# A change to a kernel

A Trainium2 kernel in raw Bass. Each change is traced through the code before it is run; then its result is given, and at the end why.

## The inputs

The reference program's inputs, by name, type and shape:

~~~text
x: float32 [16, 256, 256]
ctx_1024: float32 [16, 256, 256]
L0_xattn_igate_kernel: float32 [768, 8]
L0_xattn_igate_bias: float32 [8]
L0_xattn_fgate_kernel: float32 [768, 8]
L0_xattn_fgate_bias: float32 [8]
L0_xattn_outnorm_weight: float32 [8, 32]
L0_ffn_w12: float32 [8, 1024, 256]
L0_ffn_w3: float32 [8, 256, 512]
L0_ffn_gate_w: float32 [8, 256]
~~~

## The kernel

This version passes the check below. Parts that the changes do not touch are left out, as marked.

~~~python
from contextlib import ExitStack
import numpy as np
import concourse.bass as bass
from concourse import mybir
ALU = mybir.AluOpType
ACT = mybir.ActivationFunctionType
AX = mybir.AxisListType
F32 = mybir.dt.float32
F32R = mybir.dt.float32r
BF16 = mybir.dt.bfloat16
I32 = mybir.dt.int32
U32 = mybir.dt.uint32
P = 128
B, S, E = 16, 256, 256
NH, DH = 8, 32
NE, HID = 8, 512
TOPK = 2
NC = S // P
NK = E // P
HG = P // DH
NG = NH // HG
DV = DH + 1
N = B * S
NT = N // P
TILES = (N * TOPK + NE * (P - 1)) // P
ROWS = N + P
ROW = E + NE
KH = HID // P
NX = 4
NI = 4
KS = float(DH) ** -0.5
LN_EPS, HEAD_EPS, NORM_EPS = 1e-5, 1e-6, 1e-6
PARTS = 3
MASKED = -1e30
def wait(eng, sem, value):
    if isinstance(value, int) and value <= 0:
        return
    eng.wait_ge(sem, value)
class Steps:
    def __init__(self, eng, sem, base):
        self.eng, self.sem, self.base, self.n = eng, sem, base, 0
    def then(self, ins):
        ins.then_inc(self.sem, 1)
        self.n += 1
        self.eng.wait_ge(self.sem, self.base + self.n)
def build(nc, x, ctx, ctxv, ctxT, gkq, gkk, gkv, ibias, fbias, onw, w12T, w3T, gateT, ident, identb,
          maskT, trib, marks, iota, nums, out):
    qT_dram = nc.dram_tensor("qT_scratch", (B, P, NG, S), F32).ap()
    gate_dram = nc.dram_tensor("gate_scratch", (B, 2 * NH, S), F32).ap()
    negM_dram = nc.dram_tensor("negM_scratch", (PARTS, B * NH, S), BF16).ap()
    g_dram = nc.dram_tensor("g_scratch", (B, PARTS, NH, S), BF16).ap()
    table = nc.dram_tensor("token_table", (ROWS, ROW), F32).ap()
# ... lines 53 to 58 left out
    with ExitStack() as stack:
        def sb(name, shape, dt=F32, on=None):
            return (on or stack).enter_context(nc.sbuf_tensor(name, shape, dt))
        def sem(name):
            return stack.enter_context(nc.semaphore(name))
        bank = [stack.enter_context(nc.psum_tensor(f"bank{i}", [P, 512], F32)) for i in range(8)]
# ... lines 65 to 81 left out
        KT = [sb(f"kt{i}", [P, NG, S], on=early) for i in range(2)]
        KVB = [sb(f"kvb{i}", [P, NG, HG, DV], on=early) for i in range(2)]
        RM = [sb(f"rm{i}", [PARTS * (NH + 1), NH, S], BF16, on=early) for i in range(2)]
        LG = [sb(f"lg{i}", [PARTS * (NH + 1), S], BF16, on=early) for i in range(2)]
        QBD = [sb(f"qbd{i}", [P, NG, HG, S], on=early) for i in range(2)]
# ... lines 87 to 110 left out
        QTB = [sb(f"qtb{i}", [P, NG, P], on=m) for i in range(2)]
        KN = [sb(f"kn{i}", [P, E], on=m) for i in range(2)]
        AUG = [sb(f"aug{i}", [P, NC, NH, DV], on=m) for i in range(2)]
        VW = [sb(f"vw{i}", [P, NH, DV], on=m) for i in range(2)]
        D = [sb(f"d{i}", [P, HG * P], on=m) for i in range(2)]
        C = [sb(f"c{i}", [P, HG * P], on=m) for i in range(2)]
        X = [sb(f"x3_{i}", [P, NC, NH, DH], on=m) for i in range(2)]
        TOT = [sb(f"tot{i}", [P, NC * NH, DV], on=m) for i in range(2)]
# ... lines 119 to 132 left out
        SCN = NT * NE
        def rt(name, w, dt=F32):
            return sb(name, [P, w], dt, on=r)
# ... lines 136 to 144 left out
        OHP = [rt(f"ohp{i}", NI * P, BF16) for i in range(4)]
        OHJ = [rt(f"ohj{i}", NI * TILES) for i in range(4)]
        OHN = [rt(f"ohn{i}", NI * 2 * TILES, BF16) for i in range(4)]
# ... lines 148 to 150 left out
        XG = [sb(f"xg{i}", [P, ROW], on=f) for i in range(NX)]
        XH = [sb(f"xh{i}", [P, NK, P], F32R, on=f) for i in range(2)]
        XL = [sb(f"xl{i}", [P, NK, P], F32R, on=f) for i in range(2)]
        SG = [sb(f"sg{i}", [P, HID], on=f) for i in range(2)]
        HD = [sb(f"hd{i}", [P, HID], on=f) for i in range(2)]
        HTH = [sb(f"hth{i}", [P, KH, P], F32R, on=f) for i in range(2)]
        HTL = [sb(f"htl{i}", [P, KH, P], F32R, on=f) for i in range(2)]
        W3H = [sb(f"w3h{i}", [P, KH * E], F32R, on=f) for i in range(2)]
        W3L = [sb(f"w3l{i}", [P, KH * E], F32R, on=f) for i in range(2)]
        YS = [sb(f"ys{i}", [P, E], on=f) for i in range(2)]
        PC = [sb(f"pc{i}", [P, 1], on=f) for i in range(NX)]
        IXG = [sb(f"ixg{i}", [P, 1], U32, on=f) for i in range(NX)]
        IXS = [sb(f"ixs{i}", [P, 1], U32, on=f) for i in range(2)]
        f.close()
        def sems(*names):
            return tuple(sem(n) for n in names)
        def two(name):
            return [sem(f"{name}_{i}") for i in range(2)]
# ... lines 169 to 204 left out
        def gating(eng, step, peeled=4):
            for b in range(peeled):
                step(b, b % 4)
            with eng.Fori(peeled // 4, B // 4) as it:
                for x in range(4):
                    step(it * 4 + x, x)
            for b in range(B, B + 2):
                step(b, b % 4)
        def mixing(eng, step):
            for b in range(4):
                step(b, b % 2)
            with eng.Fori(2, B // 2) as it:
                step(it * 2, 0)
                step(it * 2 + 1, 1)
            for b in range(B, B + 3):
                step(b, b % 2)
        def has(b, back):
            return not isinstance(b, int) or 0 <= b - back < B
        def inversion(eng, step):
            steps = TOPK * NT // NI
            for m in range(4):
                step(m, m)
            with eng.Fori(1, steps // 4 - 1) as it:
                for i in range(4):
                    step(it * 4 + i, i)
            for m in range(steps - 4, steps):
                step(m, m % 4)
        def expert_tiles(eng, step):
            for j in range(NX):
                step(j, j)
            with eng.Fori(1, TILES // NX) as it:
                for x in range(NX):
                    step(it * NX + x, x)
            for x in range(NX):
                step(TILES // NX * NX + x, x)
        def stages(j):
            if not isinstance(j, int):
                return True, True, True
            return j < TILES, j + 1 < TILES, j >= 1
        N_CONST, N_LATE = 4, 13
        PIECES0, PIECES2 = (0, 2), tuple(range(4, B, 2))
        W0 = len(PIECES0)
        W1 = W0 + B
        W2 = W1 + len(PIECES2)
        IN0, IN1 = 16 * W0 // 2, 16 * (W0 + B // 2) // 2
        K1 = 2 * NC
        LOADS3 = 1 + HG + 2
        LOADSV = 3
        def loaded(b, i, n):
            return 16 * n * ((b - i) // 2 + 1) if isinstance(b, int) else (b - i) * (8 * n) + 16 * n
        def three_parts(eng, ops, src, k, counter):
            for q in range(PARTS):
                ops.tensor_copy(parts[:, k, q, :], src[:]).then_inc(counter, 1)
                if q + 1 < PARTS:
                    eng.wait_ge(counter, 2 * q + 1)
                    ops.tensor_tensor(rest[:, k, q, :], src[:], parts[:, k, q, :], ALU.subtract).then_inc(counter, 1)
                    eng.wait_ge(counter, 2 * q + 2)
                    src = rest[:, k, q, :]
# ... lines 263 to 268 left out
            for dst, src in ((gq, gkq), (gk, gkk), (gv, gkv)):
                sp.dma_start(dst[:], src.rearrange("p (k g) -> p k g", k=NK)).then_inc(consts_in, 16)
            def later_constants():
                for dst, src in ((ib, ibias), (fb, fbias), (id_b, identb), (mask4, maskT), (io, iota), (numbers, nums)):
                    sp.dma_start(dst[:], src).then_inc(late_consts, 16)
                sp.dma_start(gate_w[:], gateT.rearrange("p (k g) -> p k g", k=NK)).then_inc(late_consts, 16)
                sp.dma_start(tri[:], trib.rearrange("p (a q) -> p a q", a=2)).then_inc(late_consts, 16)
                sp.dma_start(onwb[:], onw.rearrange("p (h d) -> p h d", h=NH)).then_inc(late_consts, 16)
                for i in range(2):
                    sp.dma_start(LG[i][0:PARTS, :], marks[0:PARTS, 0:S]).then_inc(late_consts, 16)
                    sp.dma_start(RM[i][PARTS:PARTS * (NH + 1), :, :],
                                 marks[PARTS:PARTS * (NH + 1), :].rearrange("q (h s) -> q h s", h=NH)
                                 ).then_inc(late_consts, 16)
                sp.wait_ge(zero_rows, 1)
                sp.dma_start(table[N:ROWS, :], zrow[:]).then_inc(zero_out, 16)
                sp.dma_start(out[N:ROWS, :], zrow[:, 0:E]).then_inc(zero_out, 16)
            def stage1(b, x):
                old, o = b - 5, 1 - x % 2
                if has(b, 0) and (not isinstance(b, int) or b >= 2):
                    wait(sp, q_ready, b - 3)
                    sp.dma_start(X1[x][:], x_t[b]).then_inc(x1_in[x], 16)
                if has(b, 5):
                    sp.wait_ge(qT_ready, old + 1)
                    sp.dma_start(qT_dram[old], QT1[o][:]).then_inc(qT_out[o], 16)
                if has(b, 1):
                    y = (x + 3) % 4
                    wait(sp, gates_psum, b - 4)
                    sp.dma_start(CT1[y][:], ctxT_t[b - 1]).then_inc(ct1_in[y], 16)
                if isinstance(b, int) and b == 3:
                    later_constants()
                if has(b, 5):
                    sp.wait_ge(gates_ready, old + 1)
                    sp.dma_start(gate_dram[old], GS1[o][:]).then_inc(gate_out[o], 16)
            gating(sp, stage1, peeled=8)
            for b in range(B + 2, B + 5):
                stage1(b, b % 4)
            for i in range(2):
                sp.wait_ge(gate_out[i], 16 * (B // 2))
            for k, dst in enumerate((gi, gf)):
                sp.dma_start(dst[:], gate_dram[:, k * NH:(k + 1) * NH, :]).then_inc(pair_in, 16)
            def load_scores(b, i):
                sp.dma_start(KT[i][:], ctxT_t[b]).then_inc(in3[i], 16)
                for j in range(HG):
                    sp.dma_start(QBD[i][j * DH:(j + 1) * DH, :, j, :],
                                 qT_dram[b, j * DH:(j + 1) * DH]).then_inc(in3[i], 16)
            for i in range(2):
                sp.wait_ge(qT_out[i], 16 * (B // 2))
            sp.wait_ge(zeroed, 1)
            load_scores(0, 0)
            load_scores(1, 1)
            for q in range(PARTS):
                sp.wait_ge(g_parts, q + 1)
                sp.dma_start(g_dram[:, q], parts[:, 1, q, :]).then_inc(parts_out, 16)
            sp.wait_ge(m_parts, 2 * PARTS - 1)
            sp.dma_start(negM_dram.rearrange("a q s -> q a s"), parts[:, 0]).then_inc(parts_out, 16)
            sp.wait_ge(parts_out, 16 * (1 + PARTS))
            sp.wait_ge(zero_out, 32)
            sp.wait_ge(cols_ready, 1)
            def store(b, i):
                sp.wait_ge(x2n_ready, b + 1)
                sp.dma_start(out_t[b], X[i][:].rearrange("p c h d -> p c (h d)")).then_inc(x_out[i], 16)
                sp.dma_start(table_t[b], X2N[i][:]).then_inc(row_out[i], 16)
            def step(b, i):
                o = 1 - i
                if has(b, 0):
                    wait(sp, s_ready, 2 * NG * (b - 1))
                    sp.dma_start(LG[i][PARTS:, :], g_dram[b].rearrange("q h s -> (q h) s")).then_inc(in3[i], 16)
                    sp.dma_start(RM[i][0:PARTS, :, :],
                                 negM_dram[:, bass.ds(b * NH, NH), :]).then_inc(in3[i], 16)
                    if not isinstance(b, int) or b >= 2:
                        load_scores(b, i)
                if has(b, 2):
                    wait(sp, x_out[i], 8 * (b - 2 - i))
                    sp.dma_start(X[i][:].rearrange("p c h d -> p c (h d)"), x_t[b - 2]).then_inc(inx[i], 16)
                if has(b, 0):
                    wait(sp, inter_ready, b - 1)
                    sp.dma_start(AUG[i][:].rearrange("p c h d -> p c (h d)"), ctxv_t[b]).then_inc(inv3[i], 16)
                    sp.dma_start(KN[i][:], ctx_t[b, :, 0, :]).then_inc(inv3[i], 16)
                    sp.dma_start(QTB[i][:], qT_dram[b, :, :, P:S]).then_inc(inv3[i], 16)
                if has(b, 3):
                    store(b - 3, o)
            mixing(sp, step)
            for i in range(2):
                sp.wait_ge(x_out[i], 16 * (B // 2))
                sp.wait_ge(row_out[i], 16 * (B // 2))
            sp.wait_ge(score_ready, B)
            sp.wait_ge(w_lo, W2 + B)
            for e in range(NE):
                sp.dma_start(w3[:, e], w3T[:, e * KH * E:(e + 1) * KH * E].rearrange(
                    "p (k d) -> p k d", k=KH)).then_inc(w3_in, 16)
            sp.wait_ge(probs_ready, 1)
            sp.dma_start(table[0:N, E:ROW].rearrange("(t p) e -> p t e", p=P),
                         pw[:].rearrange("p (t e) -> p t e", e=NE)).then_inc(probs_out, 16)
            sp.wait_ge(w3_in, 16 * NE)
            sp.wait_ge(probs_out, 16)
        @block.scalar
        def _(act):
            def power(out_, log_, in_, column, counter, n, ready):
                nc.scalar.activation(log_, in_, ACT.Ln, bias=eps[:, column:column + 1]).then_inc(counter, 1)
                act.wait_ge(counter, n)
                nc.scalar.activation(out_, log_, ACT.Exp, scale=-0.5).then_inc(ready, 1)
            def high(piece, i, count, steps=1, arrived=wst_in):
                act.wait_ge(arrived[i], count)
                nc.scalar.copy(w12h[:].rearrange("p e k h -> p (e k h)")[:, bass.ds(piece * HID, HID)],
                               wst[i][:]).then_inc(w_hi, steps)
            def stage1(b, x):
                i, o = x % 2, 1 - x % 2
                if has(b, 0):
                    act.wait_ge(ln1_steps, K1 * (b + 1))
                    power(rs1[x][:], lnv1[x][:], mv1[x][:, :, 1], 0, ln1_log, b + 1, ln1_rstd)
                if has(b, 1):
                    a_ = b - 1
                    act.wait_ge(qT_psum, a_ + 1)
                    wait(act, gates_psum, a_ - 1)
                    wait(act, qT_out[o], 8 * (a_ - o))
                    nc.scalar.copy(QT1[o][:].rearrange("p k s -> p (k s)"), bank[o][:]).then_inc(qT_ready, 1)
                if has(b, 2):
                    a_ = b - 2
                    act.wait_ge(gates_psum, a_ + 1)
                    wait(act, gate_out[i], 8 * (a_ - i))
                    nc.scalar.copy(GS1[i][:], bank[2 + i][0:2 * NH, 0:S]).then_inc(gates_ready, 1)
                if x % 2 and has(b, 2):
                    old = (x - 2) % 4
                    high(b - 2, old // 2, IN0 + 4 * (b - 2 - old) + 16, steps=2)
            nc.scalar.preload_act_table_set("natural_log_exp_and_others")
            for n, piece in enumerate(PIECES0):
                high(piece, n, 16)
            act.wait_ge(eps_set, 1)
            gating(act, stage1)
            def load2(n):
                act.wait_ge(w_lo, W1 - 2 + 2 * n if n < 2 else W1 + n - 1)
                at = PIECES2[n] * HID
                act.dma_start(wst[n % 2][:], w12T[:, at:at + HID]).then_inc(wst2_in[n % 2], 16)
            def pieces2(lo, hi):
                for n in range(lo, hi):
                    high(PIECES2[n], n % 2, 16 * (n // 2 + 1), arrived=wst2_in)
                    if n + 2 < len(PIECES2):
                        load2(n + 2)
            load2(0)
            load2(1)
            pieces2(0, 2)
            act.wait_ge(pair_in, 32)
            nc.scalar.activation(fa[:], gf[:], ACT.Abs, bias=fb[:, 0:1]).then_inc(abs_ready, 1)
            act.wait_ge(abs_ready, 1)
            nc.scalar.activation(fe[:], fa[:], ACT.Exp, scale=-1.0).then_inc(pair_act, 1)
            act.wait_ge(pair_act, 1)
            nc.scalar.activation(fl[:], fe[:], ACT.Ln, bias=1.0).then_inc(log_ready, 1)
            for q in range(PARTS):
                act.wait_ge(g_rest, q + 1)
                src = g[:] if q == 0 else rest[:, 1, q - 1, :]
                nc.scalar.copy(parts[:, 1, q, :], src).then_inc(g_parts, 1)
            act.wait_ge(g_ready, 1)
            nc.scalar.activation(dcol[:, 0, :], g[:, 0:P], ACT.Exp, bias=negM[:, P - 1:P])
            nc.scalar.activation(dcol[:, 1, :], negM[:, P:S], ACT.Exp, bias=M[:, P - 1:P])
            nc.scalar.activation(dcol[:, 2:4, :].rearrange("p a s -> p (a s)"), mx[:], ACT.Exp,
                                 scale=-1.0).then_inc(dcol_ready, 1)
            pieces2(2, len(PIECES2))
            def step(b, i):
                o = 1 - i
                if has(b, 1):
                    act.wait_ge(pv_group, 2 * NG * (b - 1) + NG)
                    wait(act, x2_ready, b - 2)
                    nc.scalar.copy(TOT[o][:, 0:NH, :].rearrange("p h d -> p (h d)"),
                                   bank[4][:, 0:NH * DV]).then_inc(o0_taken, 1)
                def weights(n):
                    if has(b, 0):
                        k = b * 2 * NG + n
                        act.wait_ge(e_ready, k + 1)
                        wait(act, c_ready, k - 1)
                        nc.scalar.activation(D[n % 2][:], bank[n % 2][:], ACT.Exp).then_inc(d_ready, 1)
                weights(0)
                weights(1)
                if has(b, 0):
                    act.wait_ge(kv_psum, b + 1)
                    wait(act, inter_ready, b - 1)
                    for j in range(HG):
                        lo, hi = j * DH, (j + 1) * DH
                        kv = bank[6][lo:hi, 0:NG * HG * DV].rearrange("p (n j d) -> p n j d", n=NG, j=HG)
                        nc.scalar.mul(KVB[i][lo:hi, :, j, :], kv[:, :, j, :], KS).then_inc(kvb_ready, 1)
                weights(2)
                if has(b, 1):
                    act.wait_ge(cen_ready, b)
                    wait(act, row_out[o], 8 * (b - 1 - o))
                    wait(act, x2t_psum, b - 2)
                    nc.scalar.activation(X2N[o][:].rearrange("p c (h d) -> p (c h) d", h=NH),
                                         TOT[o][:, :, 0:DH], ACT.Square).then_inc(sq_ready, 1)
                if has(b, 3):
                    act.wait_ge(x2t_psum, b - 2)
                    wait(act, score_psum, b - 3)
                    nc.scalar.copy(X2T[:].rearrange("p k s -> p (k s)"), bank[7][:]).then_inc(x2t_ready, 1)
                weights(3)
                if has(b, 2):
                    act.wait_ge(late_steps, 2 * NC * (b - 1))
                    power(rs3[:], lnv3[:], mv3[:, :, 1], 0, var3_log, b - 1, rstd3)
                if has(b, 1):
                    act.wait_ge(z_ready, b)
                    power(zp[:], lnz[:], z2[:], 1, z_log, b, zpow_ready)
                if has(b, 0):
                    high(b + B, i, IN1 + 8 * (b - i) + 16)
            mixing(act, step)
            act.wait_ge(r_diff, 1)
            nc.scalar.activation(ex[:], first[:], ACT.Exp).then_inc(r_exp, 1)
            def expert(j, x):
                i, o = x % 2, 1 - x % 2
                up, ahead, down = stages(j)
                if up:
                    act.wait_ge(up_ready, 2 * j + 1)
                    wait(act, hd_ready, j - 1)
                    nc.scalar.activation(SG[i][:], bank[2 * i][:], ACT.Silu).then_inc(sg_ready, 1)
                if down:
                    act.wait_ge(ht_psum, j)
                    wait(act, y_psum, j - 2)
                    nc.scalar.copy(HTH[o][:].rearrange("p k s -> p (k s)"), bank[5][:]).then_inc(hth_ready, 1)
                if ahead:
                    act.wait_ge(xt_psum, j + 2)
                    wait(act, up_ready, 2 * j)
                    nc.scalar.copy(XH[o][:].rearrange("p k s -> p (k s)"), bank[4][:, 0:E]).then_inc(xh_ready, 1)
                if up:
                    e = act.value_load(etab[0:1, bass.ds(j, 1)], min_val=0, max_val=NE - 1)
                    wait(act, y_psum, j - 1)
                    nc.scalar.copy(W3H[i][:], w3[:, bass.ds(e, 1)].rearrange("p a k d -> p (a k d)")
                                   ).then_inc(w3h_ready, 1)
                if ahead:
                    weigh(j + 1, (x + 1) % NX)
            def weigh(j, x):
                act.wait_ge(xg_in[x], (16 // NX) * (j - x) + 16)
                wait(act, ys_ready, j - NX + 1)
                e = act.value_load(etab[0:1, bass.ds(j, 1)], min_val=0, max_val=NE - 1)
                nc.scalar.copy(PC[x][:], XG[x][:, bass.ds(e + E, 1)]).then_inc(pc_ready, 1)
            act.wait_ge(tables, 1)
            act.wait_ge(w3_in, 16 * NE)
            act.wait_ge(xt_psum, 1)
            nc.scalar.copy(XH[0][:].rearrange("p k s -> p (k s)"), bank[4][:, 0:E]).then_inc(xh_ready, 1)
            weigh(0, 0)
            expert_tiles(act, expert)
        @block.vector
        def _(dve):
            v = nc.vector
            v.memset(zeros[:], 0.0).then_inc(pair_dve, 1)
            v.memset(eps[:, 0:1], LN_EPS)
            v.memset(eps[:, 1:2], HEAD_EPS).then_inc(eps_set, 1)
            v.memset(zrow[:], 0.0).then_inc(zero_rows, 1)
            dve.wait_ge(consts_in, 16 * N_CONST)
            v.tensor_tensor(gc[:], gk[:], gv[:], ALU.add).then_inc(gc_ready, 1)
            def statistics(counter, b, rows_, st_, mv_):
                for c in range(NC):
                    v.bn_stats(st_[:, c, :], rows_[:, c]).then_inc(counter, 1)
                dve.wait_ge(counter, K1 * b + NC)
                dve.sem_inc(dve_carrier, 1)
                for c in range(NC):
                    v.bn_aggr(mv_[:, c, :], st_[:, c, :]).then_inc(counter, 1)
            def stage1(b, x):
                if has(b, 0):
                    dve.wait_ge(x1_in[x], 4 * (b - x) + 16)
                    statistics(ln1_steps, b, X1[x], st1[x], mv1[x])
                if has(b, 1):
                    a_, y, o = b - 1, (x - 1) % 4, 1 - x % 2
                    dve.wait_ge(ln1_rstd, a_ + 1)
                    wait(dve, qT_psum, a_ - 1)
                    for c in range(NC):
                        ins = v.tensor_scalar(Q1[o][:, c, :], X1[y][:, c, :], mv1[y][:, c, 0:1],
                                              rs1[y][:, c:c + 1], ALU.subtract, ALU.mult)
                    ins.then_inc(q_ready, 1)
            gating(dve, stage1)
            for i in range(2):
                v.memset(QBD[i][:], 0.0)
                ins = v.memset(KVB[i][:], 0.0)
            ins.then_inc(zeroed, 1)
            dve.wait_ge(late_consts, 16 * N_LATE)
            st = Steps(dve, pair_dve, 1)
            dve.wait_ge(pair_in, 32)
            dve.wait_ge(pair_dve, 1)
            st.then(v.tensor_scalar(fm[:], gf[:], fb[:, 0:1], 0.0, ALU.add, ALU.min))
            dve.wait_ge(log_ready, 1)
            st.then(v.tensor_tensor(lsg[:], fm[:], fl[:], ALU.subtract))
            st.then(v.tensor_tensor_scan(cs[:], lsg[:], zeros[:], 0.0, ALU.add, ALU.add))
            st.then(v.scalar_tensor_tensor(g[:], gi[:], ib[:, 0:1], cs[:], ALU.add, ALU.subtract))
            dve.sem_inc(g_there, 1)
            st.then(v.tensor_tensor_scan(M[:], g[:], g[:], -3.0e38, ALU.max, ALU.max))
            st.then(v.tensor_scalar(negM[:], M[:], -1.0, None, ALU.mult))
            v.tensor_tensor(mx[:], cs[:], M[:], ALU.add).then_inc(g_ready, 1)
            three_parts(dve, v, negM, 0, m_parts)
            dve.wait_ge(cols_psum, 1)
            v.tensor_copy(cols[:].rearrange("p a q -> p (a q)"), bank[0][:]).then_inc(cols_ready, 1)
            routing = Steps(dve, r_steps, 0)
            EARLY = NC * (B - 1)
            def te(t):
                return t[:].rearrange("p (t e) -> p t e", e=NE)
            def top2(lo, hi):
                cut = slice(lo, hi)
                io_e = io[:, 0:NE].unsqueeze(1).broadcast_to([P, hi - lo, NE])
                def over_e(t):
                    return t[:, cut].unsqueeze(2).broadcast_to([P, hi - lo, NE])
                def argmax(src, best, onehot):
                    routing.then(v.tensor_reduce(best[:, cut], src, AX.X, ALU.max))
                    routing.then(v.tensor_tensor(te(ta)[:, cut], src, over_e(best), ALU.is_equal))
                    routing.then(v.scalar_tensor_tensor(te(tb)[:, cut], te(ta)[:, cut], float(-NE), io_e,
                                                   ALU.mult, ALU.add))
                    routing.then(v.tensor_reduce(first[:, cut], te(tb)[:, cut], AX.X, ALU.min))
                    routing.then(v.tensor_tensor(te(onehot)[:, cut], te(tb)[:, cut], over_e(first), ALU.is_equal))
# ... lines 569 to 573 left out
            def heads(t):
                return t[:].unsqueeze(2).broadcast_to([P, NC * NH, DH])
# ... lines 576 to 581 left out
                def combine(n):
                    if main:
                        k = b * 2 * NG + n
                        dve.wait_ge(s_ready, k + 1)
                        dve.wait_ge(d_ready, k + 1)
                        wait(dve, pv_group, k - 1)
                        v.scalar_tensor_tensor(C[n % 2][:], bank[2 + n % 2][:], KS, D[n % 2][:],
                                               ALU.mult, ALU.mult).then_inc(c_ready, 1)
# ... lines 590 to 645 left out
                    assert st.n == K3, st.n
                if isinstance(b, int) and b == B + 2:
                    dve.wait_ge(score_ready, B - 1)
                    dve.wait_ge(inter_ready, B)
                    top2(0, EARLY)
                if has(b, 3):
                    dve.wait_ge(score_psum, b - 2)
                    v.tensor_copy(scores[:, bass.ds((b - 3) * NC, NC), :],
                                  bank[6][:, NH * DV:NH * DV + NC * NE].rearrange("p (c e) -> p c e", c=NC)
                                  ).then_inc(score_ready, 1)
            mixing(dve, step)
            st = routing
            def over_all(t):
                return t[:].unsqueeze(2).broadcast_to([P, NT, NE])
            def probabilities():
                v.tensor_tensor(first[:], m2[:], m1[:], ALU.subtract).then_inc(r_diff, 1)
                dve.wait_ge(r_exp, 1)
                st.then(v.tensor_scalar(den2[:], ex[:], 1.0, None, ALU.add))
                st.then(v.reciprocal(p1[:], den2[:]))
                st.then(v.tensor_tensor(p2[:], ex[:], p1[:], ALU.mult))
                st.then(v.tensor_tensor(te(ta), te(oh1), over_all(p1), ALU.mult))
                st.then(v.tensor_tensor(te(tb), te(oh2), over_all(p2), ALU.mult))
                v.tensor_tensor(pw[:], ta[:], tb[:], ALU.add).then_inc(probs_ready, 1)
            def tile_experts():
                st.then(v.tensor_tensor(later[:].rearrange("p (t e) -> p t e", e=NE - 1),
                                        io[:, 0:TILES].unsqueeze(2).broadcast_to([P, TILES, NE - 1]),
                                        base[:, 1:NE].unsqueeze(1).broadcast_to([P, TILES, NE - 1]), ALU.is_ge))
                st.then(v.tensor_reduce(count[:], later[:].rearrange("p (t e) -> p t e", e=NE - 1), AX.X, ALU.add))
                st.then(v.tensor_copy(etab[:], count[:]))
            v.memset(zer[:], 0.0)
            dve.wait_ge(score_ready, B)
            for i in range(2):
                dve.wait_ge(x_out[i], 16 * (B // 2))
                dve.wait_ge(row_out[i], 16 * (B // 2))
            top2(EARLY, NT)
            v.tensor_tensor(abf[:], oh1[:], oh2[:], ALU.add).then_inc(r_ones, 1)
            dve.wait_ge(r_counts, 1)
            rank = bank[0][:, 0:SCN]
            tot = bank[0][:, SCN:2 * SCN]
            for e in range(NE):
                ins = v.tensor_tensor_scan(te(cum)[:, :, e], tot.rearrange("p (t e) -> p t e", e=NE)[:, :, e], zer[:],
                                           0.0, ALU.add, ALU.add)
            st.then(ins)
            st.then(v.tensor_scalar(nei[:], te(cum)[:, NT - 1, :], float(P - 1), None, ALU.add))
            st.then(v.tensor_scalar(neb[:], nei[:], 7, None, ALU.arith_shift_right))
            st.then(v.tensor_copy(nef[:], neb[:]))
            st.then(v.memset(base[:, 0:1], 0.0))
            st.then(v.tensor_tensor_scan(base[:, 1:], nef[:], zer[:, 0:NE], 0.0, ALU.add, ALU.add))
            st.then(v.tensor_tensor(slotS[:], cum[:], tot, ALU.subtract))
            st.then(v.tensor_tensor(slotS[:], slotS[:], rank, ALU.add))
            st.then(v.scalar_tensor_tensor(te(slotS), base[:, 0:NE].unsqueeze(1).broadcast_to([P, NT, NE]), float(P),
                                           te(slotS), ALU.mult, ALU.add))
            for k, oh in enumerate((oh1, oh2)):
                st.then(v.tensor_tensor(ta[:], oh[:], slotS[:], ALU.mult))
                st.then(v.tensor_reduce(slot[:].rearrange("p (t k) -> p t k", k=TOPK)[:, :, k], te(ta), AX.X, ALU.add))
            st.then(v.tensor_copy(sloti[:], slot[:]))
            v.tensor_scalar(sj[:], sloti[:], 7, None, ALU.arith_shift_right)
            st.then(v.tensor_scalar(sp_[:], sloti[:], P - 1, None, ALU.bitwise_and))
            v.tensor_copy(jf[:], sj[:])
            st.then(v.tensor_copy(pf[:], sp_[:]))
            def hots(m, i):
                at = bass.ds(m * NI, NI)
                wait(dve, inverted, m - 3)
                v.tensor_tensor(OHP[i][:].rearrange("p (n q) -> p n q", n=NI),
                                io[:, 0:P].unsqueeze(1).broadcast_to([P, NI, P]),
                                pf[:, at].unsqueeze(2).broadcast_to([P, NI, P]), ALU.is_equal)
                v.tensor_tensor(OHJ[i][:].rearrange("p (n j) -> p n j", n=NI),
                                io[:, 0:TILES].unsqueeze(1).broadcast_to([P, NI, TILES]),
                                jf[:, at].unsqueeze(2).broadcast_to([P, NI, TILES]),
                                ALU.is_equal).then_inc(hots_made, 1)
                if isinstance(m, int) and m == TOPK * NT // NI - 4:
                    probabilities()
            inversion(dve, hots)
            tile_experts()
            dve.wait_ge(inverted, TOPK * NT // NI)
            st.then(v.tensor_scalar(fil[:], bank[1][:, TILES:2 * TILES], 0.0, io[:, P:P + 1], ALU.is_equal, ALU.mult))
            st.then(v.scalar_tensor_tensor(count[:], bank[1][:, TILES:2 * TILES], float(P), fil[:], ALU.mult, ALU.add))
            st.then(v.tensor_tensor(count[:], count[:], bank[1][:, 0:TILES], ALU.add))
            v.tensor_scalar(index[:], count[:], float(-P), None, ALU.add).then_inc(tables, 1)
            def low(j, i):
                dve.wait_ge(xh_ready, j + 1)
                wait(dve, up_ready, 2 * (j - 1))
                v.tensor_tensor(XL[i][:].rearrange("p k s -> p (k s)"), bank[4][:, 0:E],
                                XH[i][:].bitcast(F32).rearrange("p k s -> p (k s)"),
                                ALU.subtract).then_inc(xl_ready, 1)
            def expert(j, x):
                i, o = x % 2, 1 - x % 2
                up, ahead, down = stages(j)
                if down:
                    dve.wait_ge(hth_ready, j)
                    wait(dve, y_psum, j - 2)
                    v.tensor_tensor(HTL[o][:].rearrange("p k s -> p (k s)"), bank[5][:],
                                    HTH[o][:].bitcast(F32).rearrange("p k s -> p (k s)"),
                                    ALU.subtract).then_inc(htl_ready, 1)
                if up:
                    dve.wait_ge(sg_ready, j + 1)
                    dve.wait_ge(up_ready, 2 * (j + 1))
                    wait(dve, ht_psum, j - 1)
                    v.tensor_tensor(HD[i][:], SG[i][:], bank[2 * i + 1][:], ALU.mult).then_inc(hd_ready, 1)
                if ahead:
                    low(j + 1, 1 - i)
                if down:
                    dve.wait_ge(y_psum, j)
                    dve.wait_ge(pc_ready, j)
                    wait(dve, y_added, 16 * (j - 2))
                    v.tensor_scalar(YS[o][:], bank[6][:, 0:E], PC[(x - 1) % NX][:, 0:1], None, ALU.mult).then_inc(ys_ready, 1)
                if up:
                    e = dve.value_load(etab[0:1, bass.ds(j, 1)], min_val=0, max_val=NE - 1)
                    dve.wait_ge(w3h_ready, j + 1)
                    wait(dve, y_psum, j - 1)
                    v.tensor_tensor(W3L[i][:], w3[:, bass.ds(e, 1)].rearrange("p a k d -> p (a k d)"),
                                    W3H[i][:].bitcast(F32), ALU.subtract).then_inc(w3l_ready, 1)
            low(0, 0)
            dve.wait_ge(w3_in, 16 * NE)
            dve.wait_ge(tables, 1)
            expert_tiles(dve, expert)
        @block.gpsimd
        def _(pool):
            q = nc.gpsimd
            def low(piece, i, count, steps=1):
                pool.wait_ge(w_hi, count)
                at = bass.ds(piece * HID, HID)
                q.tensor_tensor(w12l[:].rearrange("p e k h -> p (e k h)")[:, at], wst[i][:],
                                w12h[:].bitcast(F32).rearrange("p e k h -> p (e k h)")[:, at],
                                ALU.subtract).then_inc(w_lo, steps)
            def load_w(piece, i, count):
                wait(pool, w_lo, count)
                pool.sem_inc(pool_carrier, 1)
                q.dma_start(wst[i][:], w12T[:, bass.ds(piece * HID, HID)]).then_inc(wst_in[i], 16)
            def stage1(b, x):
                if x % 2:
                    if has(b, 0):
                        load_w(b, x // 2, max(b - 1, 1) if isinstance(b, int) else b - 1)
                    if has(b, 2):
                        low(b - 2, (x - 2) % 4 // 2, W0 + b - 1, steps=2)
            for n, piece in enumerate(PIECES0):
                load_w(piece, n, 0)
            for n, piece in enumerate(PIECES0):
                low(piece, n, n + 1)
            gating(pool, stage1)
            for n in range(2):
                low(PIECES2[n], n % 2, W1 + n + 1)
            pool.wait_ge(g_there, 1)
            pool.sem_inc(g_rest, 1)
            for k in range(PARTS - 1):
                pool.wait_ge(g_parts, k + 1)
                src = g[:] if k == 0 else rest[:, 1, k - 1, :]
                q.tensor_tensor(rest[:, 1, k, :], src, parts[:, 1, k, :], ALU.subtract).then_inc(g_rest, 1)
            for n in range(2, len(PIECES2)):
                low(PIECES2[n], n % 2, W1 + n + 1)
            pool.wait_ge(cols_ready, 1)
            def step(b, i):
                pb, o = b - 2, 1 - i
                if has(b, 0):
                    pool.wait_ge(inv3[i], loaded(b, i, LOADSV))
                    wait(pool, inter_ready, b - 1)
                    q.tensor_tensor(VW[i][:], AUG[i][:, 0],
                                    cols[:, 0, bass.ds(b * NH, NH)].unsqueeze(2).broadcast_to([P, NH, DV]),
                                    ALU.mult).then_inc(vw_ready, 1)
                if has(b, 2) and not (isinstance(b, int) and b == B + 1):
                    parts_ = [TOT[i][:, c * NH:(c + 1) * NH, 0:DH] for c in range(NC)]
                    pool.wait_ge(sc_ready, pb + 1)
                    for c in range(NC):
                        ins = q.tensor_tensor(parts_[c], parts_[c], sc[:, c * NH:(c + 1) * NH].unsqueeze(2)
                                              .broadcast_to([P, NH, DH]), ALU.mult).then_inc(mix_steps, 1)
                    for c in range(NC):
                        pool.wait_ge(mix_steps, 2 * NC * pb + c + 1)
                        if c == NC - 1:
                            pool.sem_inc(y_done, 1)
                        q.tensor_tensor(parts_[c], parts_[c], onwb[:], ALU.mult).then_inc(mix_steps, 1)
                    pool.wait_ge(inx[i], 8 * (pb - i) + 16)
                    for c in range(NC):
                        pool.wait_ge(mix_steps, 2 * NC * pb + NC + c + 1)
                        ins = q.tensor_tensor(X[i][:, c], X[i][:, c], parts_[c], ALU.add)
                    ins.then_inc(x2_ready, 1)
                if has(b, 0):
                    load_w(b + B, i, W2 - 1 + b)
                if has(b, 1):
                    low(b - 1 + B, o, W2 + b)
            mixing(pool, step)
            def number(m, i):
                pool.wait_ge(hots_made, m + 1)
                wait(pool, inverted, m - 3)
                q.tensor_tensor(OHN[i][:].rearrange("p (n a j) -> p n a j", n=NI, a=2),
                                OHJ[i][:].rearrange("p (n j) -> p n j", n=NI).unsqueeze(2)
                                .broadcast_to([P, NI, 2, TILES]),
                                numbers[:, bass.ds(m * (2 * NI), 2 * NI)].rearrange("p (n a) -> p n a", a=2)
                                .unsqueeze(3).broadcast_to([P, NI, 2, TILES]), ALU.mult).then_inc(hots_ready, 1)
            inversion(pool, number)
            def gather(j, x):
                wait(pool, xt_psum, j - NX + 1)
                wait(pool, pc_ready, j - NX + 1)
                pool.sem_inc(pool_carrier, 1)
                q.tensor_copy(IXG[x][:], index[:, bass.ds(j, 1)]).then_inc(ixg_ready, 1)
                pool.wait_ge(ixg_ready, j + 1)
                pool.sem_inc(pool_carrier, 1)
                q.indirect_dma_start(out=XG[x][:], out_offset=None, in_=table,
                                     in_offset=bass.IndirectOffsetOnAxis(ap=IXG[x][:, 0:1], axis=0)
                                     ).then_inc(xg_in[x], 16)
            def add(j, i):
                wait(pool, y_added, 16 * j)
                pool.sem_inc(pool_carrier, 1)
                q.tensor_copy(IXS[i][:], index[:, bass.ds(j, 1)]).then_inc(ixs_ready, 1)
                pool.wait_ge(ixs_ready, j + 1)
                pool.wait_ge(ys_ready, j + 1)
                pool.sem_inc(pool_carrier, 1)
                q.indirect_dma_start(out=out, out_offset=bass.IndirectOffsetOnAxis(ap=IXS[i][:, 0:1], axis=0),
                                     in_=YS[i][:], in_offset=None, compute_op=ALU.add).then_inc(y_added, 16)
            def expert(j, x):
                if not isinstance(j, int) or j + NX - 1 < TILES:
                    gather(j + NX - 1, (x - 1) % NX)
                if stages(j)[2]:
                    add(j - 1, 1 - x % 2)
            pool.wait_ge(tables, 1)
            pool.wait_ge(probs_out, 16)
            for i in range(2):
                pool.wait_ge(x_out[i], 16 * (B // 2))
                pool.wait_ge(row_out[i], 16 * (B // 2))
            pool.wait_ge(zero_out, 32)
            for x in range(NX - 1):
                gather(x, x)
            expert_tiles(pool, expert)
            pool.wait_ge(y_added, 16 * TILES)
        @block.tensor
        def _(pe):
            mm = nc.tensor.matmul
            pe.wait_ge(consts_in, 16 * N_CONST)
            pe.wait_ge(gc_ready, 1)
            def turn(b, i):
                pe.wait_ge(q_ready, b + 1)
                wait(pe, qT_ready, b - 1)
                for k in range(NK):
                    for c in range(NC):
                        ins = nc.tensor.transpose(bank[i][:, k * S + c * P:k * S + (c + 1) * P],
                                                  Q1[i][:, c, k * P:(k + 1) * P], id_f[:])
                ins.then_inc(qT_psum, 1)
            def gates(b, x):
                pe.wait_ge(qT_ready, b + 1)
                pe.wait_ge(ct1_in[x], 4 * (b - x) + 16)
                wait(pe, gates_ready, b - 1)
                i = x % 2
                o = bank[2 + i][0:2 * NH, 0:S]
                for k in range(NK):
                    mm(o, gq[:, k, :], QT1[i][:, k, :], start=(k == 0), stop=False)
                for k in range(NK):
                    ins = mm(o, gc[:, k, :], CT1[x][:, k, :], start=False, stop=(k == NK - 1))
                ins.then_inc(gates_psum, 1)
            def stage1(b, x):
                if has(b, 1):
                    turn(b - 1, 1 - x % 2)
                if has(b, 2):
                    gates(b - 2, (x - 2) % 4)
            gating(pe, stage1)
            pe.wait_ge(dcol_ready, 1)
            for k in range(4):
                ins = nc.tensor.transpose(bank[0][:, k * P:(k + 1) * P], dcol[:, k, :], id_f[:])
            ins.then_inc(cols_psum, 1)
            pe.wait_ge(cols_ready, 1)
            pe.wait_ge(late_consts, 16 * N_LATE)
            def step(b, i):
                main, last, late, o = has(b, 0), has(b, 1), has(b, 3), 1 - i
                def exponents(n):
                    c, hg = n // NG, n % NG
                    k = b * 2 * NG + n
                    wait(pe, d_ready, k - 1)
                    mm(bank[n % 2][:], LG[i][:, c * P:(c + 1) * P],
                       RM[i][:, hg * HG:(hg + 1) * HG, c * P:(c + 1) * P], start=True, stop=False)
                    mm(bank[n % 2][:], id_b[:], mask4[:], start=False, stop=True).then_inc(e_ready, 1)
                    wait(pe, c_ready, k - 1)
                    mm(bank[2 + n % 2][:], KT[i][:, hg, c * P:(c + 1) * P],
                       QBD[i][:, hg, :, c * P:(c + 1) * P], start=True, stop=True).then_inc(s_ready, 1)
                def values(vb, vi, n):
                    c, hg = n // NG, n % NG
                    pe.wait_ge(c_ready, vb * 2 * NG + n + 1)
                    if n == 0:
                        pe.wait_ge(inv3[vi], loaded(vb, vi, LOADSV))
                        wait(pe, o0_taken, vb)
                    if n == NG:
                        wait(pe, o1_taken, vb)
                    for j in range(HG):
                        h = hg * HG + j
                        ins = mm(bank[4 + c][:, h * DV:(h + 1) * DV], C[n % 2][:, j * P:(j + 1) * P],
                                 AUG[vi][:, c, h, :], start=True, stop=True)
                    ins.then_inc(pv_group, 1)
                if main:
                    pe.wait_ge(in3[i], loaded(b, i, LOADS3))
                    exponents(0)
                if last:
                    values(b - 1, o, 2)
# ... lines 935 to 978 left out
            def invert(m, i):
                first, end = isinstance(m, int) and m == 0, isinstance(m, int) and m == TOPK * NT // NI - 1
                pe.wait_ge(hots_ready, m + 1)
                for k in range(NI):
                    ins = mm(bank[1][:, 0:2 * TILES], OHP[i][:, k * P:(k + 1) * P],
                             OHN[i][:, k * 2 * TILES:(k + 1) * 2 * TILES], start=first and k == 0, stop=end and k == NI - 1)
                ins.then_inc(inverted, 1)
            inversion(pe, invert)
            def rows(j, x):
                pe.wait_ge(xg_in[x], (16 // NX) * (j - x) + 16)
                wait(pe, xl_ready, j)
                for k in range(NK):
                    ins = nc.tensor.transpose(bank[4][:, k * P:(k + 1) * P], XG[x][:, k * P:(k + 1) * P], id_f[:])
                ins.then_inc(xt_psum, 1)
# ... lines 993 to 995 left out
                def half_up(half):
                    acc = bank[2 * i + half][:]
                    for k in range(NK):
                        wh = w12h[:, bass.ds(e, 1), k, half * HID:(half + 1) * HID].rearrange("p a h -> p (a h)")
                        wl = w12l[:, bass.ds(e, 1), k, half * HID:(half + 1) * HID].rearrange("p a h -> p (a h)")
                        mm(acc, XH[i][:, k, :], wl, start=(k == 0), stop=False)
                        mm(acc, XL[i][:, k, :], wh, start=False, stop=False)
                        ins = mm(acc, XH[i][:, k, :], wh, start=False, stop=(k == NK - 1))
                    ins.then_inc(up_ready, 1)
# ... lines 1005 to 1034 left out
_OUT = (ROWS, E)
def kernel(x, ctx_1024, L0_xattn_igate_kernel, L0_xattn_igate_bias, L0_xattn_fgate_kernel,
# ... lines 1037 to 1049 left out
    marks[PARTS:] = np.tile(np.repeat(np.eye(NH), S, axis=1), (PARTS, 1))
    ins = {
# ... lines 1052 to 1056 left out
        "ibias": np.tile(a["ib"], B)[:, None],
        "fbias": np.tile(a["fb"], B)[:, None],
# ... lines 1059 to 1064 left out
        "maskT": np.tile(np.where(p > q, MASKED, 0.0), (1, HG)).astype(bf),
# ... lines 1066 to 1073 left out
    for name, v in ins.items():
        arrays["in_" + name] = np.ascontiguousarray(v)
        args.append(nc.dram_tensor("in_" + name, v.shape, mybir.dt.from_np(v.dtype), kind="ExternalInput").ap())
    args.append(nc.dram_tensor("out_rows", _OUT, F32, kind="ExternalOutput").ap())
# ... lines 1078 to 1081 left out
~~~

## The check

Each version is built for the chip and then run in the instruction-level simulator with its race detector on. The run must end, and the outputs must be finite and agree with the reference within bounds. A version can fail by a data race, a semaphore race, a deadlock, NaN or inf, wrong values, a read of memory that it has not written, or a refusal by the build. The simulator fills memory that was never written with NaN and refuses most reads of bytes that still belong to an earlier tile.

## Change 1, to the kernel above

~~~diff
--- before.py
+++ after.py
@@ -406,7 +406,6 @@
                         load2(n + 2)
             load2(0)
             load2(1)
-            pieces2(0, 2)
             act.wait_ge(pair_in, 32)
             nc.scalar.activation(fa[:], gf[:], ACT.Abs, bias=fb[:, 0:1]).then_inc(abs_ready, 1)
             act.wait_ge(abs_ready, 1)
@@ -422,7 +421,7 @@
             nc.scalar.activation(dcol[:, 1, :], negM[:, P:S], ACT.Exp, bias=M[:, P - 1:P])
             nc.scalar.activation(dcol[:, 2:4, :].rearrange("p a s -> p (a s)"), mx[:], ACT.Exp,
                                  scale=-1.0).then_inc(dcol_ready, 1)
-            pieces2(2, len(PIECES2))
+            pieces2(0, len(PIECES2))
             def step(b, i):
                 o = 1 - i
                 if has(b, 1):
@@ -783,15 +782,13 @@
             for n, piece in enumerate(PIECES0):
                 low(piece, n, n + 1)
             gating(pool, stage1)
-            for n in range(2):
-                low(PIECES2[n], n % 2, W1 + n + 1)
             pool.wait_ge(g_there, 1)
             pool.sem_inc(g_rest, 1)
             for k in range(PARTS - 1):
                 pool.wait_ge(g_parts, k + 1)
                 src = g[:] if k == 0 else rest[:, 1, k - 1, :]
                 q.tensor_tensor(rest[:, 1, k, :], src, parts[:, 1, k, :], ALU.subtract).then_inc(g_rest, 1)
-            for n in range(2, len(PIECES2)):
+            for n in range(len(PIECES2)):
                 low(PIECES2[n], n % 2, W1 + n + 1)
             pool.wait_ge(cols_ready, 1)
             def step(b, i):
~~~

### Trace

1. Hunks in order.
 - Act, first: `pieces2(0, 2)` leaves its place after `load2(1)`, so `act.wait_ge(pair_in, 32)` follows the DMA directly. Touched: wst, w12h, w_hi, w_lo, wst2_in.
 - Act, second: `pieces2(0, len(PIECES2))` now runs after the dcol activations.
 - Pool: the loop for n = 0, 1 before `wait_ge(g_there, 1)` goes. One loop over all n follows the g subtractions. Touched: w12l, w12h, wst, w_lo, w_hi.

2. Constants. PIECES0 = (0, 2), W0 = 2, W1 = 18, PIECES2 = 4, 6, 8, 10, 12, 14, W2 = 24. Pool's gating runs `low(b - 2, ...)` at b = 3, 5, ..., 17, which is eight calls of steps=2, so w_lo goes 2 + 16 = 18. Act's gating `high` calls likewise bring w_hi to 18. Both are untouched.

3. Waits removed at the old places. Act loses wst2_in[0] and wst2_in[1] at 16, and w_lo at 19 and 20 from load2(2) and load2(3). Pool loses w_hi at 19 and 20. All reappear later in the same streams.

4. Does act still hold its counts? load2(0) needs w_lo 16 and load2(1) needs 18; pool reaches 18 from gating alone. high for n=0 waits wst2_in[0] >= 16 and raises w_hi to 19. load2(2) waits w_lo >= W1 + 1 = 19. Pool's `low` for n=0 waits w_hi >= W1 + 1 = 19 and raises w_lo to 19. Middle trip n=2: wst2_in[0] >= 32, w_hi 21, load2(4) waits w_lo 21, which low n=2 gives. Last n=5: wst2_in[1] >= 48, w_hi 24, no load; low n=5 gives w_lo 24 = W2. Counts agree.

5. Could act and pool now wait on each other? Act copies g parts before pieces2; pool subtracts before its lows. Pool waits g_there and adds g_rest 1. Act q=0 gives g_parts 1, pool gives g_rest 2, act q=1 gives g_parts 2, pool gives g_rest 3, act q=2 gives g_parts 3. Pool is then free for low n=0 and needs w_hi 19, for which act needs g_ready and the dcol activations.

6. Does g_ready need either moved block? Vector gives g_there after the scalar_tensor_tensor into g, then M, negM and `mx ... then_inc(g_ready, 1)`. Those depend on pair_in, log_ready, late_consts and zeros. SP's pair_in follows gate_out, given by gating; log_ready comes from act's fl activation, now earlier. No w_lo or w_hi count of the moved blocks appears there, so the path ends.

7. Other engines that might hang. PE waits dcol_ready, posted before pieces2. Vector's `cols_ready` follows cols_psum. SP waits g_parts, m_parts, cols_ready, and w_lo only at `W2 + B` after mixing. Pool waits cols_ready after its lows, and no step of the lows needs pool past that line. No cycle shows.

8. Are the staging buffers safe? wst[0] is refilled by load2(2) only after act's own high n=0 wait and w_lo 19, whose subtraction reads wst[0]; completion is what the attached `then_inc(w_lo, steps)` signals. An activation ahead on act's queue could be unfinished at a DMA issue, but low n=0 itself waited for w_hi 19, posted when that copy completed. wst2_in has one DMA in flight per slot, and the DMA page of the Trainium skill says a full 16 means all data landed. That condition holds here.

9. Mixing: `load_w(b + B, i, W2 - 1 + b)` at b=0 waits w_lo 23, after low n=4 on slot 0; at b=1 it waits 24, after low n=5 on slot 1. The waits still cover the last readers.

10. Did a removed wait also guard the pair buffers, which may reuse stage-1 space (allocation left out)? fa is written after pair_in, which SP posts after every gate_out. Pool's first write of `rest[:, 1, 0, :]` comes after g_there and g_parts >= 1. g_there stands after `st.then` on g. These guards do not pass through the moved weight pieces.

11. Is `pool.sem_inc(g_rest, 1)`, now right after gating's last low, a false completion signal? It announces only that g_there was met; act's q=0 reads g, written by Vector and finished before g_there. The low on piece 15 posts its own w_lo, so nothing of it rides on g_rest.

12. Operands: no new name, shape or engine. The piece columns 4..14 even stay apart from 0, 2 and the odd pieces, so w12h and w12l are fully written before expert use. The left-out part of step holds no moved line.

13. Weighing: every count recurs in order and no cycle or overwrite was found. The riskiest access is load2(2) into wst[0] after the moved copy, closed by `act.wait_ge(w_lo, ...)` at 19. The forecast is a pass, with a change of timing only.

Verdict before the run: it passes the check (chance of passing: 95 in 100).

### Result

The version passed the check.

## Why change 1 passed

A near version deadlocked:

~~~text
DeadlockException: Deadlock detected!
simulate(): machine quiescent with 23 timeline(s) still parked — deadlock:
  core 0 I-1691: parked on SemWait { wait: SyncWait { sync_type: semaphore, id: 139, ant_name: Some("cols_psum"), wait_mode: sem_ge_imm, wait_value: Some(1), wait_reg: None }, receive_overhead_ns: 7 }
  core 0 I-267: parked on SemWait { wait: SyncWait { sync_type: semaphore, id: 131, ant_name: Some("g_parts"), wait_mode: sem_ge_imm, wait_value: Some(1), wait_reg: None }, receive_overhead_ns: 0 }
[cut]
~~~

From that version to this one:

~~~diff
--- before.py
+++ after.py
@@ -783,6 +783,4 @@
                 low(piece, n, n + 1)
             gating(pool, stage1)
-            for n in range(2):
-                low(PIECES2[n], n % 2, W1 + n + 1)
             pool.wait_ge(g_there, 1)
             pool.sem_inc(g_rest, 1)
@@ -791,5 +789,5 @@
                 src = g[:] if k == 0 else rest[:, 1, k - 1, :]
                 q.tensor_tensor(rest[:, 1, k, :], src, parts[:, 1, k, :], ALU.subtract).then_inc(g_rest, 1)
-            for n in range(2, len(PIECES2)):
+            for n in range(len(PIECES2)):
                 low(PIECES2[n], n % 2, W1 + n + 1)
             pool.wait_ge(cols_ready, 1)
~~~

The risk is a cycle between act and pool. With `pieces2(0, len(PIECES2))` placed after the dcol activations, act posts w_hi = 19 only after its g-part copies, and those wait `act.wait_ge(g_rest, q + 1)`. Pool supplies g_rest with `pool.sem_inc(g_rest, 1)`. What keeps this right is that pool's single loop `for n in range(len(PIECES2))` now stands behind the g subtractions, so pool reaches the `sem_inc` without needing w_hi above 18.

The near version kept `for n in range(2): low(PIECES2[n], ...)` in front. By the code, its first `low` waits w_hi >= W1 + 1 = 19 while act waits g_rest >= 1, so neither moves. The two printed waits follow from that. Without act's copy, g_parts stays 0; I-267 is likely SP's `sp.wait_ge(g_parts, q + 1)`, since pool stands earlier. Without dcol_ready the tensor engine never posts cols_psum, so I-1691 is likely the vector queue at `dve.wait_ge(cols_psum, 1)`. The w_hi and g_rest waits are not in the printed part of the message. The rule comes from the code: two in-order queues must not each wait on an increment that lies behind the other's wait.

On a chip. No chip run of this version is shown, and a pass in the simulator leaves that open.

The trace in hindsight. The forecast was right. Step 5 decided it: it followed g_rest and g_parts to the end and found that pool meets w_hi 19 only afterwards. Step 6 added that g_ready needs no moved weight piece. The counts 18, 19, 21 and 24 recompute, as do the waits 23 and 24 in mixing.

One inference in step 12 does not follow, although its conclusion stands: "so w12h and w12l are fully written". The pieces it names are 0 to 15; pieces 16 to 31 come from `high(b + B, ...)` and `low(b - 1 + B, ...)` in mixing. The change does not touch those. Step 10 rested on an allocation that is left out; the pass settles in the simulator that no race was reported there.

To carry over. When work is moved later on one queue, list the semaphores it posts and check that no other queue waits on them before posting what the first queue now needs earlier; the partner's block may have to move too.
